# A change to a kernel

A Trainium2 kernel in raw Bass. Each change is traced through the code before it is run; then its result is given, and at the end why.

## The inputs

From the reference program:

~~~python
kernel_name = 'mk_seq_postln_d1_jaxref_r4_6c9aba'
~~~

The reference program's inputs, by name, type and shape:

~~~text
L0_attn_x: float32 [1, 4096, 256]
L0_attn_Wq: float32 [256, 256]
L0_attn_bq: float32 [256]
L0_attn_Wk: float32 [256, 64]
L0_attn_bk: float32 [64]
L0_attn_Wv: float32 [256, 64]
L0_attn_bv: float32 [64]
L0_attn_Wo: float32 [256, 256]
L0_attn_bo: float32 [256]
L0_ffn_W_r: float32 [256, 256]
L0_ffn_W_k: float32 [256, 256]
L0_ffn_W_v: float32 [256, 256]
L0_ffn_mu_r: float32 [256]
L0_ffn_mu_k: float32 [256]
~~~

## The kernel

This version passes the check below. Parts that the changes do not touch are left out, as marked.

~~~python
from contextlib import ExitStack
import concourse.bass as bass
from concourse import mybir
F32 = mybir.dt.float32
BF16 = mybir.dt.bfloat16
ALU = mybir.AluOpType
ACT = mybir.ActivationFunctionType
AX_X = mybir.AxisListType.X
P = 128
HEADS = 16
GROUPS = 4
HPG = HEADS // GROUPS
WINDOW = 128
BLK = 128
SUB = 32
NSUB = BLK // SUB
TILE_KEYS = WINDOW + SUB
SB_BLKS = 4
SB = SB_BLKS * BLK
NTILE = GROUPS * NSUB
TPB = 3
NMAXB = -(-NTILE // TPB)
NSCORE = 2 * GROUPS
PARTS = 3
MPARTS = 2
Q_PART = (0, 1, 2, 0, 1, 0)
K_PART = (0, 0, 0, 1, 1, 2)
Q_RUNS = (3, 2, 1)
NREP = len(Q_PART)
VCOL = 32
MASKED = -1e30
RING = 4
EPS = 1e-5
def attention_channel_mix(nc, x_nat, x_feat, w_first, w_rest, out):
    S, D = out.shape[1], out.shape[2]
    DH = D // HEADS
    DKV = GROUPS * DH
    DC = D // P
    NBLK = S // BLK
    NSB = S // SB
    QCH = D // P
    NCH = QCH + 1
    ROWS = NREP * DH
    SCALE = float(DH) ** -0.5
    assert 2 * DKV == P and ROWS == 96 and NBLK % SB_BLKS == 0 and NSB % 2 == 0
    N_COLS = NCH + 2 * DC
    MU_COL = NCH
    assert QCH * 2 == HPG and GROUPS * SUB == BLK
    out_blk = out.rearrange("b (t p) d -> (b t) p d", p=BLK)
    q_dram = nc.dram_tensor("q_parts", [2, SB_BLKS, QCH, PARTS, P, BLK], BF16, kind="Internal").ap()
    k_dram = nc.dram_tensor("k_parts", [PARTS, DKV, S], BF16, kind="Internal").ap()
    SPILLS = 16
    Q_STACKS = 16 * len(Q_RUNS)
    STACKS = 16 * NREP + Q_STACKS
    MAX_IN = 16 * MPARTS
    with ExitStack() as ctx:
        def sb(name, shape, dt=F32):
            return ctx.enter_context(nc.sbuf_tensor(name, shape, dt))
        def bank(name, dt=F32):
            return ctx.enter_context(nc.psum_tensor(name, [P, 512], dt))
        def sem(name):
            return ctx.enter_context(nc.semaphore(name))
        ident = sb("ident", [P, P])
        ident_b = sb("ident_b", [P, P], BF16)
        edge_f = sb("edge_f", [P, 2, SUB])
        edge_mask = sb("edge_mask", [P, 2, SUB], BF16)
        first_f = sb("first_f", [P, NSUB, TILE_KEYS])
        first_mask = sb("first_mask", [P, NSUB, TILE_KEYS], BF16)
        first = sb("first", [P, N_COLS + DC * NCH * P])
        small_cols = first[:, 0:N_COLS]
        wqkv = first[:, N_COLS:].rearrange("p (c n) -> p c n", c=DC)
        rest_w = sb("rest_w", [P, D + DC * D + 3 * DC * D])
        bo_b = rest_w[:, 0:D]
        wo = rest_w[:, D:D + DC * D].rearrange("p (c n) -> p c n", c=DC)
        w_t = rest_w[:, D + DC * D:].rearrange("p (w c n) -> p w c n", w=3, c=DC)
        minus_half = sb("minus_half", [P, 2])
        edge_k = sb("edge_k", [P, GROUPS, 2 * RING * NSUB, SUB], BF16)
        warm = sb("warm", [P, 1])
        idle_rows = sb("idle_rows", [P, 512], BF16)
        x_in = sb("x_in", [P, 2, SB_BLKS, D])
        x_bo = sb("x_bo", [P, 4, D])
        x_t = sb("x_t", [P, 2, DC, SB])
        kv_proj = sb("kv_proj", [P, SB])
        rest = sb("rest", [P, NCH, SB])
        parts_k = sb("parts_k", [P, PARTS, SB], BF16)
        parts_q = sb("parts_q", [P, SB_BLKS, QCH, PARTS, BLK], BF16)
        qs = sb("qs", [P, 2, SB_BLKS, HPG, GROUPS, BLK], BF16)
        ks = sb("ks", [P, 2, GROUPS, WINDOW + SB], BF16)
        vals = sb("vals", [P, 2, SB_BLKS, GROUPS, VCOL])
        q_tiles = sb("q_tiles", [P, 2, NTILE, HPG * SUB], BF16)
        neg_max = sb("neg_max", [P, NTILE])
        max_parts = sb("max_parts", [P, NTILE, MPARTS], BF16)
        max_rows = sb("max_rows", [P, 2, SUB], BF16)
        probs = sb("probs", [P, 2, NSCORE, HPG * BLK])
        att_q = sb("att_q", [P, HPG * NSUB, VCOL])
        recip = sb("recip", [P, HPG * NSUB])
        att = sb("att", [P, NSUB, HPG, DH])
        att_c = sb("att_c", [P, DC, BLK])
        y1 = sb("y1", [P, D])
# ... lines 100 to 106 left out
        x2 = sb("x2", [P, 3, D])
        x2_t = sb("x2_t", [P, DC, 1 + SB])
        diff = sb("diff", [P, DC, BLK])
        mix = sb("mix", [P, 2, DC, BLK])
# ... lines 111 to 120 left out
        proj_ps = bank("proj_ps")
        head_banks = ((proj_ps, max_ps[0], max_ps[1]), (gen0, gen1, av_ps))
        s_ident = sem("s_ident")
        s_const = sem("s_const")
# ... lines 125 to 135 left out
        s_proj = sem("s_proj")
        s_pcp = sem("s_pcp")
        s_vtr = sem("s_vtr")
        s_val = sem("s_val")
        s_hi = sem("s_hi")
        s_rest = sem("s_rest")
# ... lines 142 to 145 left out
        s_stack = sem("s_stack")
        s_stack0 = sem("s_stack0")
        s_stack_head = sem("s_stack_head")
        s_stack_rest = sem("s_stack_rest")
        s_spill_k0 = sem("s_spill_k0")
        s_spill_q0 = sem("s_spill_q0")
# ... lines 152 to 156 left out
        s_maxrow = sem("s_maxrow")
        s_maxin = [sem("s_maxin0"), sem("s_maxin1")]
        s_score = sem("s_score")
        s_exp = sem("s_exp")
        s_prob = sem("s_prob")
        s_av = sem("s_av")
        s_att_q = sem("s_att_q")
        s_recip = sem("s_recip")
        s_att = sem("s_att")
        s_att_c = sem("s_att_c")
        s_wo_ps = sem("s_wo_ps")
        s_y1 = sem("s_y1")
        s_y2 = sem("s_y2")
        s_ln = [sem("s_ln1"), sem("s_ln2")]
        s_rstd = [sem("s_rstd1"), sem("s_rstd2")]
        s_shift = [sem("s_shift1"), sem("s_shift2")]
        s_x2 = sem("s_x2")
        s_x2tr = sem("s_x2tr")
        s_x2t = sem("s_x2t")
        s_x2p = sem("s_x2p")
        s_diff = sem("s_diff")
        s_mix = sem("s_mix")
        s_r = sem("s_r")
        s_k = sem("s_k")
        s_tanh = sem("s_tanh")
        s_relu = sem("s_relu")
        s_act_k = sem("s_act_k")
        s_v = sem("s_v")
        s_gated = sem("s_gated")
        s_out = sem("s_out")
        s_store = [sem("s_store0"), sem("s_store1")]
        def on(u):
            return 0 <= u < NBLK
        def ahead(u, first=2):
            return u % SB_BLKS == 0 and first <= u // SB_BLKS < NSB
        def of_piece(p):
            return (0, 0, BLK) if p == 0 else (0, BLK, SB) if p == 1 else (p - 1, 0, SB)
        def part(p, m, a):
            s, c0, c1 = of_piece(p)
            if m == 0:
                return by_block(parts_k[:, a, c0:c1])
            return parts_q[:, c0 // BLK:c1 // BLK, m - 1, a]
        def by_block(ap):
            return ap.rearrange("p (j t) -> p j t", t=BLK)
        def loaded(s):
            return (s // 2 + 1) * 16
        def feat_here(p):
            return (s_xt_head, 16) if p == 0 else (s_xt[(p - 1) % 2], loaded(p - 1))
        def spilled_k(p):
            return (s_spill_k0, 16) if p == 0 else (s_spill_k, p * 16)
        def spilled_q(p):
            return (s_spill_q0, SPILLS) if p == 0 else (s_spill_q, p * SPILLS)
        def stacked(t):
            j, s = t % SB_BLKS, t // SB_BLKS
            if s == 0:
                return (s_stack_rest if j else s_stack_head, STACKS)
            return (s_stack, s * Q_STACKS) if j else (s_stack0, s * STACKS)
        def scored(t, i):
            if t == 0:
                return i // 2 + 1
            return t * NSCORE - NSCORE // 2 + i + 1
        def half_of(t):
            return range(NSCORE) if t else range(1, NSCORE, 2)
        def max_bank(t, i):
            if t % SB_BLKS in (1, 2, 3) and t:
                return (max_ps[0], max_ps[1], proj_ps)[i % 3]
            return max_ps[i % 2]
        block = ctx.enter_context(nc.Block())
        @block.sync
        def _(sp):
            def load_feat(p):
                s, c0, c1 = of_piece(p)
                if s >= 2:
                    sp.wait_ge(s_proj, (p - 1) * NCH)
                    sp.nop(nofuse=True)
                sp.dma_start(x_t[:, s % 2, :, c0:c1], x_feat[s][:, :, c0:c1]).then_inc(feat_here(p)[0], 16)
            def load_nat(s):
                if s >= 2:
                    sp.wait_ge(s_xbo, (s - 1) * SB_BLKS)
                    sp.nop(nofuse=True)
                sp.dma_start(x_in[:, s % 2], x_nat[s]).then_inc(s_x[s % 2], 16)
            def spill_q(p):
                s, c0, c1 = of_piece(p)
                sp.wait_ge(s_lo, p * NCH + NCH)
                sp.nop(nofuse=True)
                sp.dma_start(q_dram[s % 2, c0 // BLK:c1 // BLK].rearrange("j m a p t -> p (j m a) t"),
                             parts_q[:, c0 // BLK:c1 // BLK].rearrange("p j m a t -> p (j m a) t")
                             ).then_inc(spilled_q(p)[0], 16)
            def spill_k(p):
                s, c0, c1 = of_piece(p)
                sp.wait_ge(s_lo, p * NCH + 1)
                sp.nop(nofuse=True)
                sp.dma_start(k_dram[:, :, bass.ds(s * SB + c0, c1 - c0)].rearrange("a p t -> p a t"),
                             parts_k[0:DKV, :, c0:c1]).then_inc(spilled_k(p)[0], 16)
            def stack_k(p):
                s, c0, c1 = of_piece(p)
                sp.wait_ge(*spilled_k(p))
                if s >= 2:
                    sp.wait_ge(s_score, scored((s - 1) * SB_BLKS - 1, NSCORE - 1))
                sp.nop(nofuse=True)
                for rep in range(NREP):
                    src = k_dram[K_PART[rep]].rearrange("(g d) t -> d g t", d=DH)
                    rows = slice(rep * DH, (rep + 1) * DH)
                    if s == 0:
                        sp.dma_start(ks[rows, 0, :, WINDOW + c0:WINDOW + c1],
                                     src[:, :, c0:c1]).then_inc(s_stack_rest if p else s_stack_head, 16)
                    else:
                        sp.dma_start(ks[rows, s % 2],
                                     src[:, :, bass.ds(s * SB - WINDOW, WINDOW + SB)]).then_inc(s_stack0, 16)
            def stack_q(p, lo, hi):
                s = of_piece(p)[0]
                sp.wait_ge(*spilled_q(p))
                if s >= 2:
                    sp.wait_ge(s_score, scored((s - 1) * SB_BLKS - 1, NSCORE - 1))
                row = 0
                for run in Q_RUNS:
                    sp.dma_start(qs[row:row + run * DH, s % 2, lo:hi].rearrange("r j (m x) g t -> r (j m) (x g t)", m=QCH),
                                 q_dram[s % 2, lo:hi, :, 0:run].rearrange("j m a (d y) t -> (a d) (j m) (y t)", d=DH)
                                 ).then_inc(stacked(s * SB_BLKS + lo)[0], 16)
                    row += run * DH
            def max_in(t):
                sp.wait_ge(s_maxrow, t + 1)
                sp.nop(nofuse=True)
                for a in range(MPARTS):
                    sp.dma_start(qs[ROWS + a:ROWS + a + 1, t // SB_BLKS % 2, t % SB_BLKS].rearrange("a h g t -> a (h g t)"),
                                 max_rows[a::MPARTS, t % 2]).then_inc(s_maxin[t % 2], 16)
            def store(t):
                sp.wait_ge(s_out, t + 1)
                sp.nop(nofuse=True)
                sp.dma_start(out_blk[t], out_t[:, t % 2]).then_inc(s_store[t % 2], 16)
            load_feat(0)
            load_feat(1)
            load_nat(0)
            load_feat(2)
            spill_k(0)
            spill_q(0)
            spill_k(1)
            stack_k(0)
            spill_q(1)
            stack_k(1)
            stack_q(1, 1, SB_BLKS)
            spill_k(2)
            max_in(0)
            load_nat(1)
            sp.dma_start(rest_w[:, :], w_rest).then_inc(s_restw, 16)
            max_in(1)
            load_feat(3)
            spill_q(2)
            max_in(2)
# ... lines 306 to 342 left out
            for buf in range(2):
                sp.wait_ge(s_store[buf], 16 * (NBLK // 2) + 1)
                sp.nop(nofuse=True)
        @block.gpsimd
        def _(pool):
            def x_plus_bo(t):
                if t >= 4:
                    pool.wait_ge(s_y1, t - 4 + 1)
                pool.wait_ge(s_x[t // SB_BLKS % 2], loaded(t // SB_BLKS))
                if t == 0:
                    pool.wait_ge(s_restw, 16)
                nc.gpsimd.tensor_tensor(x_bo[:, t % 4], x_in[:, t // SB_BLKS % 2, t % SB_BLKS], bo_b,
                                        ALU.add).then_inc(s_xbo, 1)
            def low_part(p, m):
                s, c0, c1 = of_piece(p)
                pool.wait_ge(s_mid, p * NCH + m + 1)
                nc.gpsimd.tensor_tensor(part(p, m, 2), by_block(rest[:, m, c0:c1]), part(p, m, 1),
                                        ALU.subtract).then_inc(s_lo, 1)
            def mask(t, i):
                if t == 0 and i % 2 == 0:
                    return
                pool.wait_ge(s_exp, scored(t, i))
                pool.nop(nofuse=True)
                v = probs[:, t % 2, i].rearrange("p (h q) -> p h q", q=BLK)
                sign = 1 if i % 2 else -1
                nc.gpsimd.affine_select(out=v, in_=v, compare_op=ALU.is_ge if i % 2 else ALU.is_gt, fill=0.0,
                                        base=0, pattern=[[0, HPG], [sign, BLK]],
                                        channel_multiplier=-sign).then_inc(s_prob, 1)
            def root(t, i):
                pool.wait_ge(s_ln[i], t * 3 + 3)
                nc.gpsimd.tensor_tensor(rstd[:, i:i + 1], var[:, i:i + 1], minus_half[:, i:i + 1],
                                        ALU.pow).then_inc(s_rstd[i], 1)
                pool.wait_ge(s_rstd[i], t + 1)
                nc.gpsimd.tensor_scalar(shift[:, i:i + 1], mv[:, i, 0:1], rstd[:, i:i + 1], -1.0, ALU.mult,
                                        ALU.mult).then_inc(s_shift[i], 1)
            def difference(t):
                pool.wait_ge(s_x2t, t + 1)
                if t:
                    pool.wait_ge(s_mix, t * 4)
                if t and t % SB_BLKS == 0:
                    pool.wait_ge(s_x2p, t // SB_BLKS)
                k0 = t % SB_BLKS * BLK
                nc.gpsimd.tensor_tensor(diff[:, :, :], x2_t[:, :, k0 + 1:k0 + 1 + BLK], x2_t[:, :, k0:k0 + BLK],
                                        ALU.subtract).then_inc(s_diff, 1)
            def constants():
# ... lines 388 to 394 left out
                nc.gpsimd.affine_select(out=first_f[:, :, :], in_=first_f[:, :, :], compare_op=ALU.is_ge, fill=MASKED,
                                        base=-WINDOW, pattern=[[SUB, NSUB], [1, TILE_KEYS]],
                                        channel_multiplier=0).then_inc(s_const, 1)
                pool.wait_ge(s_ident, 1)
                for h in range(HPG):
                    q = slice(h * SUB, (h + 1) * SUB)
                    pool.wait_ge(s_const, 5 + h)
                    nc.gpsimd.affine_select(out=first_f[q, :, WINDOW:], in_=first_f[q, :, WINDOW:],
                                            compare_op=ALU.is_ge, fill=MASKED, base=0, pattern=[[0, NSUB], [-1, SUB]],
                                            channel_multiplier=1).then_inc(s_const, 1)
# ... lines 405 to 511 left out
            mask(30, 5)
            mask(30, 4)
            mask(30, 7)
            mask(30, 6)
            difference(28)
            root(26, 1)
            mask(31, 1)
            root(29, 0)
            mask(31, 2)
            mask(31, 5)
            mask(31, 3)
            mask(31, 0)
            mask(31, 4)
            mask(31, 7)
            mask(31, 6)
            difference(29)
            root(30, 0)
            root(27, 1)
            difference(30)
            root(31, 0)
            root(28, 1)
            difference(31)
            root(29, 1)
            root(30, 1)
            root(31, 1)
        @block.scalar
        def _(act):
            def high_part(p, m):
                s, c0, c1 = of_piece(p)
                ps = head_banks[p][m] if p < 2 else proj_ps
                act.wait_ge(s_proj, p * NCH + m + 1)
                if s:
                    if m:
                        act.wait_ge(s_spill_q, (p - 1) * SPILLS)
                    else:
                        act.wait_ge(s_spill_k, (p - 1) * 16)
                    if p == 2:
                        act.wait_ge(*(spilled_q(0) if m else spilled_k(0)))
                nc.scalar.activation(part(p, m, 0), by_block(ps[:, 0:c1 - c0]), ACT.Identity,
                                     bias=small_cols[:, m:m + 1]).then_inc(s_hi, 1)
                if m == 0:
                    if s:
                        act.wait_ge(s_vtr, p)
                    nc.scalar.activation(kv_proj[:, c0:c1], ps[:, 0:c1 - c0], ACT.Identity,
                                         bias=small_cols[:, 0:1]).then_inc(s_pcp, 1)
            def middle_part(p, m):
                s, c0, c1 = of_piece(p)
                act.wait_ge(s_rest, p * NCH + m + 1)
                nc.scalar.copy(part(p, m, 1), by_block(rest[:, m, c0:c1])).then_inc(s_mid, 1)
            def edge_keys(t):
                j, s = t % SB_BLKS, t // SB_BLKS
                act.wait_ge(*stacked(t if s == 0 else s * SB_BLKS))
                if t >= RING:
                    act.wait_ge(s_maxsc, (t - RING + 2) * NMAXB)
                slot = edge_k[0:ROWS].rearrange("r g (e n b) k -> r g e n (b k)", e=2, b=NSUB)
                keys = ks[0:ROWS, s % 2, :, WINDOW + j * BLK:WINDOW + (j + 1) * BLK]
                nc.scalar.copy(slot[:, :, :, t % RING], keys.unsqueeze(2).to_broadcast([ROWS, GROUPS, 2, BLK])
                               ).then_inc(s_edge, 1)
            def exps(t, i):
                if t == 0 and i % 2 == 0:
                    return
                act.wait_ge(s_score, scored(t, i))
                if i <= 1 and t >= 2:
                    act.wait_ge(s_av, t - 1)
                nc.scalar.activation(probs[:, t % 2, i], score_ps[i % 2][:, :], ACT.Exp, scale=SCALE).then_inc(s_exp, 1)
            def first_norm(t):
                act.wait_ge(s_shift[0], t + 1)
                if t >= 3:
                    act.wait_ge(s_x2tr, t - 3 + 1)
                    act.wait_ge(s_y2, t - 3 + 1)
                nc.scalar.activation(x2[:, t % 3], y1[:, :], ACT.Identity, bias=shift[:, 0:1],
                                     scale=rstd[:, 0:1]).then_inc(s_x2, 1)
            def x2_t_copy(t):
                act.wait_ge(s_x2tr, t + 1)
                if t >= SB_BLKS:
                    act.wait_ge(s_mix, (t - 2) * 4)
                k0 = 1 + t % SB_BLKS * BLK
                nc.scalar.copy(x2_t[:, :, k0:k0 + BLK],
                               gen1[:, 0:DC * BLK].rearrange("p (c q) -> p c q", q=BLK)).then_inc(s_x2t, 1)
            def tanh(t):
                act.wait_ge(s_r, t + 1)
                if t >= 1:
                    act.wait_ge(s_gated, t - 1 + 1)
                nc.scalar.activation(tanh_r[:, t % 1], gen0[:, 0:D], ACT.Tanh, scale=0.5).then_inc(s_tanh, 1)
            def relu(t):
                act.wait_ge(s_k, t + 1)
                nc.scalar.activation(relu_k[:, :, :], gen0[:, 0:DC * BLK].rearrange("p (c q) -> p c q", q=BLK),
                                     ACT.Relu).then_inc(s_relu, 1)
            def square(t):
                act.wait_ge(s_relu, t + 1)
                if t:
                    act.wait_ge(s_v, t)
                nc.scalar.activation(act_k[:, :, :], relu_k[:, :, :], ACT.Square).then_inc(s_act_k, 1)
            def second_norm(t):
                act.wait_ge(s_shift[1], t + 1)
                if t >= 2:
                    act.wait_ge(s_store[t % 2], 16 * (t // 2) + 1)
                nc.scalar.activation(out_t[:, t % 2], y2[:, :], ACT.Identity, bias=shift[:, 1:2],
                                     scale=rstd[:, 1:2]).then_inc(s_out, 1)
            def load_first():
                act.dma_start(first[:, :], w_first).then_inc(s_first, 16)
            def warm_up():
                act.wait_ge(s_const, 1)
                nc.scalar.activation(warm[:, :], minus_half[:, 0:1], ACT.Exp)
            def stack_first():
                act.wait_ge(*spilled_q(0))
                row = 0
                for run in Q_RUNS:
                    act.dma_start(qs[row:row + run * DH, 0, 0].rearrange("r (m x) g t -> r m (x g t)", m=QCH),
                                  q_dram[0, 0, :, 0:run].rearrange("m a (d y) t -> (a d) m (y t)", d=DH)
                                  ).then_inc(s_stack_head, 16)
                    row += run * DH
            load_first()
            high_part(0, 0)
# ... lines 626 to 763 left out
            exps(30, 7)
            exps(31, 0)
            square(27)
            exps(31, 1)
            exps(31, 2)
            exps(31, 3)
            exps(31, 4)
            second_norm(26)
            exps(31, 5)
            first_norm(29)
            tanh(28)
            x2_t_copy(29)
            exps(31, 6)
            exps(31, 7)
            relu(28)
            square(28)
            first_norm(30)
            tanh(29)
            x2_t_copy(30)
            second_norm(27)
            relu(29)
            square(29)
            first_norm(31)
            tanh(30)
            x2_t_copy(31)
            second_norm(28)
            relu(30)
            square(30)
            second_norm(29)
            tanh(31)
            relu(31)
            square(31)
            second_norm(30)
            second_norm(31)
        @block.vector
        def _(dve):
            def rest_part(p, m):
                s, c0, c1 = of_piece(p)
                ps = head_banks[p][m] if p < 2 else proj_ps
                dve.wait_ge(s_hi, p * NCH + m + 1)
                if m == 0:
                    dve.wait_ge(s_pcp, p + 1)
                if s:
                    dve.wait_ge(s_lo, p * NCH - NCH + m + 1)
                nc.vector.scalar_tensor_tensor(out=by_block(rest[:, m, c0:c1]), in0=by_block(ps[:, 0:c1 - c0]),
                                               scalar=small_cols[:, m:m + 1], in1=part(p, m, 0),
                                               op0=ALU.add, op1=ALU.subtract).then_inc(s_rest, 1)
            def val_copy(p):
                s, c0, c1 = of_piece(p)
                dve.wait_ge(s_vtr, p + 1)
                if s >= 2:
                    dve.wait_ge(s_av, s * SB_BLKS - 3)
                nc.vector.tensor_copy(vals[:, s % 2, c0 // BLK:c1 // BLK, :, 0:DH],
                                      proj_ps[:, c0:c1].rearrange("p (j x g d) -> p j x g d", x=2, g=GROUPS, d=DH)[:, :, 1]
                                      ).then_inc(s_val, 1)
            def tile_q(t):
                s, j = t // SB_BLKS, t % SB_BLKS
                if j < 2:
                    dve.wait_ge(*stacked(t))
                if t >= 2:
                    dve.wait_ge(s_maxsc, (t - 1) * NMAXB)
                nc.vector.tensor_copy(q_tiles[0:ROWS, j % 2].rearrange("r n (h q) -> r n h q", q=SUB),
                                      qs[0:ROWS, s % 2, j].rearrange("r h g (n q) -> r (g n) h q", q=SUB)
                                      ).then_inc(s_tiles, 1)
            def tile_max(t, i):
                n = min(TPB, NTILE - TPB * i)
                dve.wait_ge(s_maxsc, t * NMAXB + i + 1)
                nc.vector.tensor_reduce(neg_max[:, TPB * i:TPB * i + n],
                                        max_bank(t, i)[:, 0:n * TILE_KEYS].rearrange("p (n k) -> p n k", k=TILE_KEYS),
                                        AX_X, ALU.max, negate=True).then_inc(s_max, 1)
            def turn_max(t):
                dve.wait_ge(s_max, t * NMAXB + NMAXB)
                nc.vector.tensor_copy(max_parts[:, :, 0], neg_max[:, :]).then_inc(s_mx, 1)
                dve.wait_ge(s_mx, t * 2 + 1)
                nc.vector.tensor_tensor(max_parts[:, :, 1], neg_max[:, :], max_parts[:, :, 0], ALU.subtract).then_inc(s_mx, 1)
                dve.wait_ge(s_mx, t * 2 + 2)
                if t >= 2:
                    dve.wait_ge(s_maxin[t % 2], t // 2 * MAX_IN)
                nc.vector.transpose(max_rows[:, t % 2], max_parts[:, :, :].rearrange("p n a -> p (n a)")).then_inc(s_maxrow, 1)
            def moments(t, i, y, y_done, stats):
                dve.wait_ge(y_done, t + 1)
                nc.vector.bn_stats(stats[:, :], y[:, :]).then_inc(s_ln[i], 1)
                dve.wait_ge(s_ln[i], t * 3 + 1)
                dve.nop(nofuse=True)
                nc.vector.bn_aggr(mv[:, i], stats[:, :]).then_inc(s_ln[i], 1)
                dve.wait_ge(s_ln[i], t * 3 + 2)
                nc.vector.tensor_scalar(var[:, i:i + 1], mv[:, i, 1:2], EPS, None, ALU.add).then_inc(s_ln[i], 1)
            def token_before(t):
                if t and t % SB_BLKS == 0:
                    dve.wait_ge(s_x2t, t)
                    nc.vector.tensor_copy(x2_t[:, :, 0:1], x2_t[:, :, SB:SB + 1]).then_inc(s_x2p, 1)
            def mixed(t, w):
                dve.wait_ge(s_diff, t + 1)
                if t:
                    dve.wait_ge(s_k if w else s_r, t)
                k0 = t % SB_BLKS * BLK
                for c in range(DC):
                    nc.vector.scalar_tensor_tensor(
                        out=mix[:, w, c], in0=diff[:, c],
                        scalar=small_cols[:, MU_COL + w * DC + c:MU_COL + w * DC + c + 1],
                        in1=x2_t[:, c, k0:k0 + BLK], op0=ALU.mult, op1=ALU.add).then_inc(s_mix, 1)
            def gate(t):
                dve.wait_ge(s_v, t + 1)
                dve.wait_ge(s_tanh, t + 1)
                nc.vector.scalar_tensor_tensor(out=gated[:, :], in0=tanh_r[:, t % 1], scalar=1.0,
                                               in1=gen0[:, 0:D], op0=ALU.add, op1=ALU.mult).then_inc(s_gated, 1)
            def second_residual(t):
                dve.wait_ge(s_gated, t + 1)
                dve.wait_ge(s_x2, t + 1)
                if t:
                    dve.wait_ge(s_out, t)
                nc.vector.scalar_tensor_tensor(out=y2[:, :], in0=gated[:, :], scalar=0.5,
                                               in1=x2[:, t % 3], op0=ALU.mult, op1=ALU.add).then_inc(s_y2, 1)
            def second_moments(t):
                moments(t, 1, y2, s_y2, stats2)
            def turn_out(t):
                dve.wait_ge(s_av, t + 1)
                nc.vector.transpose(att_q[:, :, :].rearrange("p b v -> p (b v)"), av_ps[:, :]).then_inc(s_att_q, 1)
            def normalise(t):
                dve.wait_ge(s_att_q, t + 1)
                nc.vector.reciprocal(recip[:, :].unsqueeze(2), att_q[:, :, DH:DH + 1]).then_inc(s_recip, 1)
                dve.wait_ge(s_recip, t + 1)
                nc.vector.tensor_tensor(att[:, :, :, :].rearrange("p n h d -> p h n d"),
                                        att_q[:, :, 0:DH].rearrange("p (h n) d -> p h n d", n=NSUB),
                                        recip[:, :].rearrange("p (h n) -> p h n", n=NSUB).unsqueeze(3)
                                        .to_broadcast([P, HPG, NSUB, DH]), ALU.mult).then_inc(s_att, 1)
            def turn_in(t):
                dve.wait_ge(s_att, t + 1)
                if t:
                    dve.wait_ge(s_wo_ps, t)
                nc.vector.transpose(att_c[:, :, :].rearrange("p c (n q) -> p n c q", q=SUB),
                                    att[:, :, :, :].rearrange("p n (c h) d -> p n c (h d)", c=DC)).then_inc(s_att_c, 1)
            def first_residual(t):
                dve.wait_ge(s_wo_ps, t + 1)
                dve.wait_ge(s_xbo, t + 1)
                if t:
                    dve.wait_ge(s_x2, t)
                nc.vector.tensor_tensor(y1[:, :], gen1[:, 0:D], x_bo[:, t % 4], ALU.add).then_inc(s_y1, 1)
            def first_moments(t):
                moments(t, 0, y1, s_y1, stats1)
            def idle_zeros():
                nc.vector.memset(idle_rows[:, :], 0.0).then_inc(s_idle, 1)
            def key_zeros():
                nc.vector.memset(ks[0:ROWS, 0, :, 0:WINDOW], 0.0).then_inc(s_zero, 1)
            def key_ones():
                nc.vector.memset(ks[ROWS:P], 1.0).then_inc(s_ones, 1)
            def other_zeros():
                nc.vector.memset(vals[:, :, :, :, DH:DH + 1], 1.0).then_inc(s_zero, 1)
                nc.vector.memset(vals[:, :, :, :, DH + 1:], 0.0).then_inc(s_zero, 1)
                nc.vector.memset(x2_t[:, :, 0:1], 0.0).then_inc(s_zero, 1)
                for buf in range(2):
                    nc.vector.memset(out_t[:, buf, 0:1], 0.0).then_inc(s_store[buf], 1)
            def identities():
                dve.wait_ge(s_ident, 1)
                nc.vector.tensor_copy(ident_b[:, :], ident[:, :]).then_inc(s_masks, 1)
            def masks():
                dve.wait_ge(s_const, 5 + HPG + 2)
                nc.vector.tensor_copy(edge_mask[ROWS:P], edge_f[ROWS:P]).then_inc(s_rows, 1)
                nc.vector.tensor_copy(first_mask[:, :, :], first_f[:, :, :]).then_inc(s_masks, 1)
            def mask_rows():
                dve.wait_ge(s_masks, 1)
                for buf in range(2):
                    nc.vector.tensor_copy(q_tiles[ROWS:P, buf].rearrange("r n (h q) -> r (n h) q", q=SUB),
                                          ident_b[ROWS:P, ROWS:P].unsqueeze(1).to_broadcast([SUB, NTILE * HPG, SUB])
                                          ).then_inc(s_rows, 1)
                dve.wait_ge(s_rows, 1)
                for role in range(2):
                    nc.vector.tensor_copy(edge_k[ROWS:P, :, role * RING * NSUB:(role + 1) * RING * NSUB],
                                          edge_mask[ROWS:P, role].unsqueeze(1).unsqueeze(1)
                                          .to_broadcast([SUB, GROUPS, RING * NSUB, SUB])).then_inc(s_rows, 1)
            key_ones()
            idle_zeros()
# ... lines 936 to 1109 left out
            first_residual(30)
            gate(28)
            first_moments(30)
            mixed(29, 0)
            mixed(29, 1)
            turn_out(31)
            normalise(31)
            turn_in(31)
            mixed(30, 0)
            second_residual(28)
            first_residual(31)
            first_moments(31)
            gate(29)
            second_moments(28)
            mixed(30, 1)
            second_residual(29)
            second_moments(29)
            mixed(31, 0)
            gate(30)
            mixed(31, 1)
            second_residual(30)
            second_moments(30)
            gate(31)
            second_residual(31)
            second_moments(31)
            token_before(31)
        @block.tensor
        def _(pe):
            def project_chunk(p, m):
                s, c0, c1 = of_piece(p)
                ps = head_banks[p][m] if p < 2 else proj_ps
                if m == 0:
                    if p == 0:
                        pe.wait_ge(s_first, 16)
                    pe.wait_ge(*feat_here(p))
                if m == 0 and p == 2:
                    pe.wait_ge(s_val, p)
                elif m == 0 and p >= 3:
                    pe.wait_ge(s_max, (s * SB_BLKS - 4) * NMAXB)
                elif m == 1 and p >= 2:
                    pe.wait_ge(s_rest, p * NCH + 1)
                elif m == 2 and p >= 2:
                    pe.wait_ge(s_max, (s * SB_BLKS - 2) * NMAXB)
                for c in range(DC):
                    ins = nc.tensor.matmul(ps[:, 0:c1 - c0], wqkv[:, c, m * P:(m + 1) * P], x_t[:, s % 2, c, c0:c1],
                                           start=(c == 0), stop=(c == DC - 1))
                ins.then_inc(s_proj, 1)
            def v_turn(p):
                s, c0, c1 = of_piece(p)
                if p == 0:
                    pe.wait_ge(s_ident, 1)
                pe.wait_ge(s_pcp, p + 1)
                if p == 0:
                    pe.wait_ge(s_rest, p * NCH + 1)
                elif p == 1:
                    pe.wait_ge(s_val, p)
                elif p >= 2:
                    pe.wait_ge(s_max, (s * SB_BLKS - 1) * NMAXB)
                for b in range(c0 // BLK, c1 // BLK):
                    ins = nc.tensor.transpose(proj_ps[:, b * BLK:(b + 1) * BLK],
                                              kv_proj[:, b * BLK:(b + 1) * BLK], ident[:, :])
                ins.then_inc(s_vtr, 1)
            def max_scores(t, i):
                j, s = t % SB_BLKS, t // SB_BLKS
                if i == 0:
                    if t == 0:
                        pe.wait_ge(s_zero, 4)
                        pe.wait_ge(s_masks, 2)
                    pe.wait_ge(s_tiles, t + 1)
                earlier = [k for k in range(i) if max_bank(t, k) is max_bank(t, i)]
                if earlier:
                    pe.wait_ge(s_max, t * NMAXB + earlier[-1] + 1)
                elif max_bank(t, i) is not proj_ps:
                    if t:
                        pe.wait_ge(s_max, (t - 1) * NMAXB + max(k for k in range(NMAXB) if max_bank(t - 1, k) is max_bank(t, i)) + 1)
                elif j == 1 and s < NSB - 1:
                    pe.wait_ge(s_rest, s * NCH + 8)
                elif j == 1 and s == NSB - 1:
                    pe.wait_ge(s_max, t * NMAXB - 6)
                elif j == 2 and s < NSB - 1:
                    pe.wait_ge(s_rest, s * NCH + 9)
                elif j == 2 and s == NSB - 1:
                    pe.wait_ge(s_max, t * NMAXB)
                elif j == 3 and s < NSB - 1:
                    pe.wait_ge(s_val, s + 3)
                elif j == 3 and s == NSB - 1:
                    pe.wait_ge(s_max, t * NMAXB)
                tiles = range(TPB * i, min(TPB * (i + 1), NTILE))
                out_ps = max_bank(t, i)[:, 0:len(tiles) * TILE_KEYS]
                if i == 0 and t:
                    pe.wait_ge(s_edge, t + 1)
                    if t == 1:
                        pe.wait_ge(s_rows, 5)
                for k, tile in enumerate(tiles):
# ... lines 1204 to 1206 left out
                    if t:
                        nc.tensor.matmul(dst[:, SUB:WINDOW], q_tiles[0:ROWS, j % 2, tile],
                                         ks[0:ROWS, s % 2, g, k0 + SUB:k0 + WINDOW], start=(k == 0), stop=False,
                                         skip_group_check=True)
                        a, b = (t - 1) % RING * NSUB + n, (RING + t % RING) * NSUB + n
                        ins = nc.tensor.matmul(dst.rearrange("p (e k) -> p e k", k=SUB)[:, 0::NSUB],
                                               q_tiles[:, j % 2, tile], edge_k[:, g, a:b + 1:b - a], start=False,
                                               stop=(k == len(tiles) - 1), skip_group_check=True)
                    else:
                        nc.tensor.matmul(dst, ident_b[:, :], first_mask[:, n], start=(k == 0), stop=False,
                                         skip_group_check=True)
                        ins = nc.tensor.matmul(dst, q_tiles[0:ROWS, j % 2, tile], ks[0:ROWS, s % 2, g, k0:k0 + TILE_KEYS],
                                               start=False, stop=(k == len(tiles) - 1), skip_group_check=True)
                ins.then_inc(s_maxsc, 1)
            def score(t, i):
                if t == 0 and i % 2 == 0:
                    return
                j, s, g = t % SB_BLKS, t // SB_BLKS, i // 2
                if i == 1 and t == 0:
                    pe.wait_ge(s_ones, 1)
                if i == 0 or (i == 1 and t == 0):
                    pe.wait_ge(s_maxin[t % 2], (t // 2 + 1) * MAX_IN)
                if t:
                    pe.wait_ge(s_exp, scored(t, i) - 2)
                elif i > 1:
                    pe.wait_ge(s_exp, scored(t, i) - 1)
                k0 = j * BLK + (WINDOW if i % 2 else 0)
                nc.tensor.matmul(score_ps[i % 2][:, :].rearrange("p (h q) -> p h q", q=BLK),
                                 ks[0:ROWS + MPARTS, s % 2, g, k0:k0 + BLK], qs[0:ROWS + MPARTS, s % 2, j, :, g, :],
                                 start=True, stop=True).then_inc(s_score, 1)
            def values(t, half):
                if half == 0:
                    if t in (0, 1) or t % SB_BLKS == 0:
                        pe.wait_ge(s_val, 1 + t if t < 2 else t // SB_BLKS + 2)
                    if t == 0:
                        pe.wait_ge(s_rest, 6)
# ... lines 1243 to 1246 left out
                if b >= 0:
                    for g in range(GROUPS):
                        ins = nc.tensor.matmul(av_ps[g * VCOL:(g + 1) * VCOL, :], vals[:, b // SB_BLKS % 2, b % SB_BLKS, g, :],
                                               probs[:, t % 2, 2 * g + half], start=(half == 0 or t == 0),
# ... lines 1251 to 1253 left out
            def second_product(t):
                pe.wait_ge(s_act_k, t + 1)
                for c in range(DC):
                    ins = nc.tensor.matmul(gen0[:, 0:D], act_k[:, c], w_t[:, 2, c], start=(c == 0),
                                           stop=(c == DC - 1))
                ins.then_inc(s_v, 1)
            def turn_x2(t):
                pe.wait_ge(s_x2, t + 1)
                for c in range(DC):
                    ins = nc.tensor.transpose(gen1[:, c * BLK:(c + 1) * BLK], x2[:, t % 3, c * P:(c + 1) * P],
                                              ident[:, :])
                ins.then_inc(s_x2tr, 1)
            def r_product(t):
                pe.wait_ge(s_mix, t * 4 + 2)
                if t == 0:
                    pe.wait_ge(s_rest, 4)
                if t:
                    pe.wait_ge(s_gated, t)
                for c in range(DC):
                    ins = nc.tensor.matmul(gen0[:, 0:D], mix[:, 0, c], w_t[:, 0, c], start=(c == 0),
                                           stop=(c == DC - 1))
                ins.then_inc(s_r, 1)
            def k_product(t):
                pe.wait_ge(s_mix, t * 4 + 4)
                pe.wait_ge(s_tanh, t + 1)
                for o in range(DC):
                    for c in range(DC):
                        ins = nc.tensor.matmul(gen0[:, o * BLK:(o + 1) * BLK], w_t[:, 1, c, o * P:(o + 1) * P],
                                               mix[:, 1, c], start=(c == 0), stop=(c == DC - 1))
                ins.then_inc(s_k, 1)
            def output_product(t):
                pe.wait_ge(s_att_c, t + 1)
                if t == 0:
                    pe.wait_ge(s_restw, 16)
                if t == 0:
                    pe.wait_ge(s_rest, 5)
                if t:
                    pe.wait_ge(s_x2t, t)
                for c in range(DC):
                    ins = nc.tensor.matmul(gen1[:, 0:D], att_c[:, c], wo[:, c], start=(c == 0),
                                           stop=(c == DC - 1))
                ins.then_inc(s_wo_ps, 1)
            def keep_running(n, ps):
                pe.wait_ge(s_idle, 1)
                if ps is av_ps:
                    pe.wait_ge(s_rest, 2 * NCH)
                for _ in range(n):
                    nc.tensor.matmul(ps[:, :], idle_rows[:, 0:P], idle_rows[:, :], start=True, stop=True)
            score(0, 0)
            project_chunk(0, 0)
# ... lines 1304 to 1496 left out
            values(30, 0)
            score(31, 5)
            values(30, 1)
            r_product(28)
            turn_x2(29)
            score(31, 6)
            score(31, 7)
            k_product(28)
            output_product(30)
            second_product(28)
            values(31, 0)
            values(31, 1)
            r_product(29)
            turn_x2(30)
            k_product(29)
            output_product(31)
            second_product(29)
            r_product(30)
            turn_x2(31)
            k_product(30)
            second_product(30)
            r_product(31)
            k_product(31)
            second_product(31)
def _columns(a, n):
    return a.reshape(n, P).T
def kernel(**inputs):
    import numpy as np
    import concourse.bacc as bacc
    from concourse.bass_utils import run_bass_kernel_spmd
    def given(name):
        return np.asarray(inputs[name])
    x = given("L0_attn_x")
    B, S, D = x.shape
    DH = D // HEADS
    NSB, DC = B * S // SB, D // P
    x_nat = x.reshape(NSB, SB_BLKS, P, D).transpose(0, 2, 1, 3)
    x_feat = x.reshape(NSB, SB, DC, P).transpose(0, 3, 2, 1)
    def by_lane(a):
        return a.reshape(a.shape[:-1] + (GROUPS, 2, 2, DH)).swapaxes(-4, -3).swapaxes(-3, -1).reshape(a.shape)
    wqkv = np.concatenate([given("L0_attn_Wk"), given("L0_attn_Wv"), by_lane(given("L0_attn_Wq"))], axis=1)
    cols = [given("L0_attn_bk"), given("L0_attn_bv"), by_lane(given("L0_attn_bq")), given("L0_ffn_mu_r"),
            given("L0_ffn_mu_k")]
    cols = np.concatenate(cols)
    w_first = np.concatenate([_columns(cols, cols.size // P)]
                             + [wqkv[c * P:(c + 1) * P] for c in range(DC)], axis=1)
    wo = given("L0_attn_Wo").reshape(GROUPS, 2, 2, DH, D).swapaxes(0, 1).reshape(D, D)
    halves = [wo] + [given(n).T for n in ("L0_ffn_W_r", "L0_ffn_W_k", "L0_ffn_W_v")]
    w_rest = np.concatenate([np.broadcast_to(given("L0_attn_bo"), (P, D))]
                            + [w[c * P:(c + 1) * P] for w in halves for c in range(DC)], axis=1)
    nc = bacc.Bacc("TRN2", target_bir_lowering=False, num_devices=1)
    arrays, args = {}, []
    for name, a in (("x_nat", x_nat), ("x_feat", x_feat), ("w_first", w_first), ("w_rest", w_rest)):
        arrays[name] = np.ascontiguousarray(a)
        args.append(nc.dram_tensor(name, a.shape, mybir.dt.from_np(a.dtype), kind="ExternalInput").ap())
    args.append(nc.dram_tensor("out_0", x.shape, F32, kind="ExternalOutput").ap())
    attention_channel_mix(nc, *args)
    r = run_bass_kernel_spmd(nc, [arrays], core_ids=[0])
    return r.results[0]["out_0"]
~~~

## The check

Each version is built for the chip and then run in the instruction-level simulator with its race detector on. The run must end, and the outputs must be finite and agree with the reference within bounds. A version can fail by a data race, a semaphore race, a deadlock, NaN or inf, wrong values, a read of memory that it has not written, or a refusal by the build. The simulator fills memory that was never written with NaN and refuses most reads of bytes that still belong to an earlier tile.

## Change 1, to the kernel above

~~~diff
--- before.py
+++ after.py
@@ -24,7 +24,7 @@
 PARTS = 3
 MPARTS = 2
 Q_PART = (0, 1, 2, 0, 1, 0)
-K_PART = (0, 0, 0, 1, 1, 2)
+K_PART = (2, 1, 0, 1, 0, 0)
 Q_RUNS = (3, 2, 1)
 NREP = len(Q_PART)
 VCOL = 32
@@ -51,7 +51,7 @@
     k_dram = nc.dram_tensor("k_parts", [PARTS, DKV, S], BF16, kind="Internal").ap()
     SPILLS = 16
     Q_STACKS = 16 * len(Q_RUNS)
-    STACKS = 16 * NREP + Q_STACKS
+    STACKS = 2 * Q_STACKS
     MAX_IN = 16 * MPARTS
     with ExitStack() as ctx:
         def sb(name, shape, dt=F32):
@@ -194,7 +194,7 @@
         def part(p, m, a):
             s, c0, c1 = of_piece(p)
             if m == 0:
-                return by_block(parts_k[:, a, c0:c1])
+                return by_block(parts_k[:, PARTS - 1 - a, c0:c1])
             return parts_q[:, c0 // BLK:c1 // BLK, m - 1, a]
         def by_block(ap):
             return ap.rearrange("p (j t) -> p j t", t=BLK)
@@ -254,15 +254,15 @@
                 if s >= 2:
                     sp.wait_ge(s_score, scored((s - 1) * SB_BLKS - 1, NSCORE - 1))
                 sp.nop(nofuse=True)
-                for rep in range(NREP):
-                    src = k_dram[K_PART[rep]].rearrange("(g d) t -> d g t", d=DH)
-                    rows = slice(rep * DH, (rep + 1) * DH)
-                    if s == 0:
-                        sp.dma_start(ks[rows, 0, :, WINDOW + c0:WINDOW + c1],
-                                     src[:, :, c0:c1]).then_inc(s_stack_rest if p else s_stack_head, 16)
-                    else:
-                        sp.dma_start(ks[rows, s % 2],
-                                     src[:, :, bass.ds(s * SB - WINDOW, WINDOW + SB)]).then_inc(s_stack0, 16)
+                cols = slice(0, WINDOW + SB) if s else slice(WINDOW + c0, WINDOW + c1)
+                lo = s * SB - WINDOW if s else c0
+                done = s_stack0 if s else s_stack_rest if p else s_stack_head
+                row = 0
+                for run in Q_RUNS:
+                    sp.dma_start(ks[row:row + run * DH, s % 2, :, cols],
+                                 k_dram[PARTS - run:].rearrange("a (d g) t -> (a d) g t", g=GROUPS)
+                                 [:, :, bass.ds(lo, cols.stop - cols.start)]).then_inc(done, 16)
+                    row += run * DH
             def stack_q(p, lo, hi):
                 s = of_piece(p)[0]
                 sp.wait_ge(*spilled_q(p))
@@ -801,8 +801,6 @@
                 s, c0, c1 = of_piece(p)
                 ps = head_banks[p][m] if p < 2 else proj_ps
                 dve.wait_ge(s_hi, p * NCH + m + 1)
-                if m == 0:
-                    dve.wait_ge(s_pcp, p + 1)
                 if s:
                     dve.wait_ge(s_lo, p * NCH - NCH + m + 1)
                 nc.vector.scalar_tensor_tensor(out=by_block(rest[:, m, c0:c1]), in0=by_block(ps[:, 0:c1 - c0]),
@@ -1147,6 +1145,7 @@
                 elif m == 0 and p >= 3:
                     pe.wait_ge(s_max, (s * SB_BLKS - 4) * NMAXB)
                 elif m == 1 and p >= 2:
+                    pe.wait_ge(s_pcp, p + 1)
                     pe.wait_ge(s_rest, p * NCH + 1)
                 elif m == 2 and p >= 2:
                     pe.wait_ge(s_max, (s * SB_BLKS - 2) * NMAXB)
@@ -1534,8 +1533,10 @@
     x_feat = x.reshape(NSB, SB, DC, P).transpose(0, 3, 2, 1)
     def by_lane(a):
         return a.reshape(a.shape[:-1] + (GROUPS, 2, 2, DH)).swapaxes(-4, -3).swapaxes(-3, -1).reshape(a.shape)
-    wqkv = np.concatenate([given("L0_attn_Wk"), given("L0_attn_Wv"), by_lane(given("L0_attn_Wq"))], axis=1)
-    cols = [given("L0_attn_bk"), given("L0_attn_bv"), by_lane(given("L0_attn_bq")), given("L0_ffn_mu_r"),
+    def by_dim(a):
+        return a.reshape(a.shape[:-1] + (GROUPS, DH)).swapaxes(-2, -1).reshape(a.shape)
+    wqkv = np.concatenate([by_dim(given("L0_attn_Wk")), given("L0_attn_Wv"), by_lane(given("L0_attn_Wq"))], axis=1)
+    cols = [by_dim(given("L0_attn_bk")), given("L0_attn_bv"), by_lane(given("L0_attn_bq")), given("L0_ffn_mu_r"),
             given("L0_ffn_mu_k")]
     cols = np.concatenate(cols)
     w_first = np.concatenate([_columns(cols, cols.size // P)]
~~~

### Trace

1. The diff, hunk by hunk.
- `K_PART` becomes (2,1,0,1,0,0); no printed line reads it after the change.
- `STACKS` goes from 16·6+48 = 144 to 2·48 = 96; it touches waits on `s_stack_head`, `s_stack_rest`, `s_stack0`.
- `part(p, 0, a)` now names `parts_k[:, PARTS - 1 - a]`; this touches `parts_k` and `k_dram`.
- `stack_k` issues three DMAs over `Q_RUNS` in place of six; it reads `k_dram` as "(d g)" and writes `ks`.
- `rest_part` loses `dve.wait_ge(s_pcp, p + 1)` for m == 0; this touches `head_banks[p][0]` and `proj_ps`.
- `project_chunk` gains `pe.wait_ge(s_pcp, p + 1)` for m == 1, p >= 2.
- The host permutes the columns of Wk and bk with `by_dim`.

2. Sizes. `assert 2 * DKV == P and ROWS == 96` gives DH = 16, DKV = 64, D = 256, DC = QCH = 2, NCH = 3. The calls run to t = 31, so NBLK = 32, S = 4096, NSB = 8, and pieces p = 0..8.

3. Do the counts of `STACKS` agree? `stack_k` now posts 3·16 = 48.
- `s_stack_head`: `stack_k(0)` 48 plus `stack_first` 48 = 96.
- `s_stack_rest`: `stack_k(1)` 48 plus `stack_q(1, 1, SB_BLKS)` 48 = 96, since `stacked(1)` names `s_stack_rest`.
- `s_stack0`: per superblock 48 from `stack_k` and 48 from the `stack_q` with lo = 0. The waits are 96 at s = 1, 384 at s = 4 and 672 at s = 7.
`done` picks `s_stack0` for s > 0, `s_stack_rest` for p = 1 and `s_stack_head` for p = 0, as the removed branches did. Each wait equals the full sum, so no count is short or unreachable.

4. Can a later superblock's increments fill an earlier wait on `s_stack0`? `stack_k` for s >= 2 waits `s_score >= scored((s - 1) * SB_BLKS - 1, NSCORE - 1)`. For s = 2 that is block 3, a block of superblock 0, which does not by itself imply the wait for 96 has passed. The issue order that decides this lies in lines 306 to 342, which are left out. The change moves no call and keeps every wait before the DMAs; it only reduces their number. No finding follows from the printed lines.

5. Does the pairing of parts hold? Slot 2 of `parts_k` now holds the high part (a = 0), slot 1 the middle, slot 0 the low; `spill_k` copies the slots in order to `k_dram`.
- run 3: `k_dram[0:]` gives low, middle, high into rows 0..47.
- run 2: `k_dram[1:]` gives middle, high into rows 48..79.
- run 1: `k_dram[2:]` gives high into rows 80..95.
In part numbers that is (2,1,0,1,0,0). `stack_q` takes `0:run`, giving (0,1,2,0,1,0). The pairs (q,k) are (0,2),(1,1),(2,0),(0,1),(1,0),(0,0). The old pairs were (0,0),(1,0),(2,0),(0,1),(1,1),(0,2). The two sets are equal. The compute writers and readers (`high_part`, `middle_part`, `low_part`, `rest_part`) reach the slots through `part`, so they agree.

6. Does the row order hold? `by_dim` reshapes the 64 columns to (g, d) and swaps them, so feature index = d·4 + g; weight and bias get the same permutation. The rearrange "a (d g) t -> (a d) g t" with g = 4 reads that order. The merge (a d) needs stride(a) = 16·stride(d): stride(d) = 4S, stride(a) = 64S, so it is uniform. Wv is unpermuted and `val_copy` takes `[:, :, 1]`, the upper 64 features, so the values are untouched.

7. Shapes and bounds of the new DMAs. The destination is `ks[row:row + run*16, s % 2, :, cols]`, shape [48, 4, n], and the source is [48, 4, n], bf16 on both sides, so the SP queue needs no cast.
- p = 0: cols 128..256, lo = 0, n = 128.
- p = 1: cols 256..640, lo = 128, n = 384.
- p = 2 (s = 1): cols 0..640, lo = 384, end 1024, written by spills 1 and 2; `spilled_k(2)` waits 32 on `s_spill_k`, which counts both.
- p = 8 (s = 7): lo = 3456, end 4096 = S, in bounds.
The partition comes from dim 0 alone and the last dim is contiguous. These DMAs are legal.

8. What did the removed wait order? In `high_part(p, 0)` ScalarE issues two activations that read `ps[:, 0:c1 - c0]`: the first writes `part(p, m, 0)` with `.then_inc(s_hi, 1)`, the second writes `kv_proj` with `.then_inc(s_pcp, 1)`. `rest_part(p, 0)` on VectorE reads `in0=by_block(ps[:, 0:c1 - c0])`, the same bank on all 128 partitions. Its remaining waits are `s_hi >= p*NCH + 1` and, for s > 0, `s_lo >= p*NCH - NCH + 1`.
- p = 0: the bank is `proj_ps`. `s_hi` reaches 1 when the first activation completes. With s = 0 the second activation has no wait and is free to run at that moment, as is VectorE's read.
- p = 1: the bank is `gen0`, with `s_hi >= 4` and the same picture.
- p = 4: `s_hi >= 13` and `s_lo >= 10`, the low part of piece 3, which says nothing of `s_pcp` reaching 5. The second activation waits `s_vtr >= 4`, a TensorE event that does not follow `s_rest` reaching 13.
- p = 8: `s_hi >= 25` and `s_lo >= 22`, again no edge.
The added `pe.wait_ge(s_pcp, p + 1)` holds TensorE only. The Trainium skill, page "PSUM — Partial Sum Buffer", states that two engines on one bank and quadrant at once raise a collision error, a ScalarE read against a VectorE read included, and that colliding readers get wrong data. The two reads are unordered from p = 0 onwards: a bank conflict.

9. Are TensorE's overwrites of that bank still ordered after the `kv_proj` read? Earlier, `s_rest >= p*NCH + 1` implied `s_pcp >= p + 1`.
- `project_chunk(p, 1)`, p >= 2: closed by the added wait.
- `v_turn(p)` writes `proj_ps` after `pe.wait_ge(s_pcp, p + 1)`: closed.
- `gen0` for p = 1: `r_product(0)` waits `s_rest >= 4`, which no longer implies `s_pcp >= 2`. It also waits `s_mix >= 2`, which follows `s_diff`, `s_x2t`, `s_x2tr`, `s_x2`; `first_norm(0)` is a ScalarE instruction, and `max_scores(0, 0)` and block 0's attention precede it. `v_turn(1)` waits `s_pcp >= 2` on TensorE's own queue, and `values(1, 0)` needs its result. Their order against `r_product(0)` is in lines left out, so this stays undecided and comes late.

10. Can the added wait deadlock? `s_pcp >= p + 1` needs `s_vtr >= p`, that is `v_turn(p - 1)`. In the passing version `s_rest >= p*NCH + 1`, on the next line, already required the same `s_pcp` count through VectorE, so no new edge appears. TensorE's wait cannot close a cycle.

11. Weighing. Counts, pairing, layout and bounds close in steps 3, 5, 6 and 7, and step 10 excludes a hang. Step 8 leaves a ScalarE read and a VectorE read of one bank without any order, at piece 0 (`proj_ps`), among the first compute instructions, and at every later piece. The missing order holds on every schedule and ranks above the undecided `gen0` item. The remaining doubt is whether the detector counts two reads of one bank; the check names PSUM bank conflicts among its races. The forecast is a data race, a bank conflict on `proj_ps` between the `kv_proj` activation and `rest_part(0, 0)`.

Verdict before the run: it fails with a data race (chance of passing: 22 in 100).

### Result

The version failed with a data race.

~~~text
PsumBankConflict: PSUM bank conflict (core 0): DVE READ(proj_ps) and the earlier Activation READ(proj_ps) both use PSUM bank 7, partitions 0-31, and nothing orders them: the earlier instruction is Activation instruction #3 and engine DVE is only synchronized with Activation instructions through #2.
Prior Instruction I-1802 : ACT Activation out=[dt.float32@kv_proj_set:[[512, 128], [1, 128]]] in=[dt.float32@proj_ps_set:[[512, 128], [1, 128]], dt.float32@first_set:[[775, 128], [1, 1]], 1, 0] func=ActivationFunctionType.Identity  update:S[s_pcp]++1
Current Instruction I-3177 : DVE TensorScalarPtr wait:S[s_hi]>=1 out=[dt.float32@rest_set:[[1536, 128], [1, 128]]] in=[dt.float32@proj_ps_set:[[512, 128], [1, 128]], dt.float32@first_set:[[775, 128], [1, 1]], dt.bfloat16@parts_k_set+1024:[[1536, 128], [1, 128]]] op0=AluOpType.add reverse0=False op1=AluOpType.subtract reverse1=False apply_transpose=False is_tensor_scalar_addr=False is_scalar_tensor_tensor=True is_tensor_tensor_scan=False negate_second_output=False  update:S[s_rest]++1
~~~

## Trying a fix

Step 8 found this: I-1802, the `kv_proj` activation (Activation #3), and I-3177, `rest_part(0, 0)` with only `s_hi>=1`, both read `proj_ps`, bank 7. VectorE must again wait for `s_pcp`, at every piece; TensorE's added wait cannot order it.

~~~diff
--- before.py
+++ after.py
@@ -802,4 +802,6 @@
                 ps = head_banks[p][m] if p < 2 else proj_ps
                 dve.wait_ge(s_hi, p * NCH + m + 1)
+                if m == 0:
+                    dve.wait_ge(s_pcp, p + 1)
                 if s:
                     dve.wait_ge(s_lo, p * NCH - NCH + m + 1)
~~~

The restored wait puts `rest_part(p, 0)` after both activations at every piece, and `s_rest` again implies `s_pcp`, which also settles the `gen0` doubt. TensorE's kept wait becomes redundant and adds no cycle. The new key layout, the count of 96 and the part pairs agree by steps 3 to 7. The remaining risk is a second fault in the reshaped key DMAs that the early conflict hid, which seems small. Chance of passing: 92 in 100.

The patched version passed the check.

The run confirms that the restored wait cures the conflict. It passed in the simulator and was not run on a chip. The patch gives up the early VectorE read; the key layout and the three merged DMAs stay. The cause's "must again wait" is too strong: an edge the other way, in which `high_part`'s `kv_proj` activation waits for `s_rest >= p * NCH + 1`, would also order the two reads. Whether that form is free of a deadlock rests on the order of the left-out calls, since `rest_part` waits for `s_lo` and that count needs ScalarE's `middle_part`.

## Why change 1 failed

The deciding rule is stated by the Trainium skill, page "PSUM — Partial Sum Buffer": two engines on one bank and quadrant at once collide, read against read included. Before the change, the wait on `s_pcp` in `rest_part` protected these same lines.

By that page a chip can be harmed too, where the two reads overlap in time: such accesses raise `PSUM_COLLISION` and colliding readers mostly get wrong data. The failing version was not run on a chip.

The trace in hindsight. Step 8 decided it. Step 11 has one false clause: the check as printed names a data race and does not name PSUM bank conflicts. Step 7's shape [48, 4, n] holds only for run = 3; runs 2 and 1 move 32 and 16 rows, which changes nothing in its conclusion. The result settles step 11's doubt: the detector counts two reads of one bank. Steps 4 and 9 rested on left-out call order. Step 9's `gen0` doubt was not settled by the failing run. In the patched version `rest_part(1, 0)` waits for `s_pcp >= 2` before it posts to `s_rest`, so `r_product(0)`'s `s_rest >= 4` implies that count if VectorE takes the chunks in piece order, which is likely but rests on left-out calls. The conflicts at pieces 1, 4 and 8 were not reached by the failing run; the patched version orders them.

To carry over. When a wait that keeps two engines' accesses to a PSUM bank apart is removed or moved to another engine, list every TensorE, ScalarE and VectorE access to that bank, reads included. Check that each pair from two different engines that shares a quadrant is still ordered. A wait on the first of two activations does not cover the second.
